# A change to a kernel

A Trainium2 kernel in raw Bass. Each change is traced through the code before it is run; then its result is given, and at the end why.

## The inputs

From the reference program:

~~~python
kernel_name = 'mk_xattn_ffn_d1_seqx_r4_3e3110'
~~~

The reference program's inputs, by name, type and shape:

~~~text
x: float32 [1, 2048, 256]
ctx_1024: float32 [1, 1601, 256]
L0_xattn_Wq: float32 [256, 256]
L0_xattn_bq: float32 [256]
L0_xattn_Wk: float32 [256, 256]
L0_xattn_bk: float32 [256]
L0_xattn_Wv: float32 [256, 256]
L0_xattn_bv: float32 [256]
L0_xattn_Wo: float32 [256, 256]
L0_xattn_bo: float32 [256]
L0_ffn_W_in: float32 [256, 1024]
L0_ffn_b_in: float32 [1024]
L0_ffn_W_out: float32 [1024, 256]
L0_ffn_b_out: float32 [256]
~~~

## The kernel

This version passes the check below. Parts that the changes do not touch are left out, as marked.

~~~python
import concourse.bass as bass
from concourse import mybir
from contextlib import ExitStack
import numpy as np
T = 2048
TC = 1601
D = 256
FF = 1024
NA, NB = 128, 16
NS, NG, NJ = 64, 16, 4
NM = 32
TOPK = int(2 * np.log(T))
AF = TC // NB
def shape_tables():
# ... lines 15 to 23 left out
    for s in range(NS):
        for m in range(NM):
# ... lines 26 to 28 left out
            elif k == 0:
                f, w, part, src = (T // 2) * part, 1, 0, 0
# ... lines 31 to 75 left out
def build(nc, x, ctx_in, wqT, wkT, wvT, wo, winT, wout, cols, rows, tab, out, at):
    f32, bf16, f16 = mybir.dt.float32, mybir.dt.bfloat16, mybir.dt.float16
    ALU, ACT, AX = mybir.AluOpType, mybir.ActivationFunctionType, mybir.AxisListType
    MAGIC = 12582912.0
# ... lines 80 to 82 left out
    with es:
        SL = 4096
        arena = es.enter_context(nc.sbuf_tensor("arena", [128, 9 * SL], f32))
        def slot(n, cols=SL, skip=0):
            return arena[:, n * SL + skip:n * SL + skip + cols]
        xs = slot(0)
# ... lines 89 to 91 left out
        BU = slot(4, 2048).rearrange("p (g c) -> p g c", g=NG)
        NM_ = slot(4, 2048, 2048).rearrange("p (g c) -> p g c", g=NG)
        ct = slot(5)
# ... lines 95 to 97 left out
        H = arena[:, 1 * SL:5 * SL].rearrange("p (f t) -> p f t", f=8)
        Hhi = arena[:, 6 * SL:8 * SL].bitcast(f16).rearrange("p (f t) -> p f t", f=8)
        Hlo5 = slot(5).bitcast(f16).rearrange("p (f t) -> p f t", f=4)
        Hlo8 = slot(8).bitcast(f16).rearrange("p (f t) -> p f t", f=4)
        yhi = slot(5, 2048).bitcast(bf16).rearrange("p (h t) -> p h t", h=2)
        ylo = slot(5, 2048, 2048).bitcast(bf16).rearrange("p (h t) -> p h t", h=2)
        def sb(name, shape, dt=f32):
            return es.enter_context(nc.sbuf_tensor(name, shape, dt))
# ... lines 106 to 110 left out
        wqT_s, wkT_s, wvT_s, wo_s = (slot(6, 512, 512 * i).rearrange("p (h n) -> p h n", h=2) for i in range(4))
        wqk, wvo = sb("wqk", [128, 2, D]), sb("wvo", [128, 2, D])
        wqbk = sb("wqbk", [128, D])
        bvo = sb("bvo", [128, D])
        bkb = slot(6, 256, 2048).rearrange("p (h n) -> p h n", h=2)
        bvb = slot(6, 256, 2304).rearrange("p (h n) -> p h n", h=2)
        winq = sb("winq", [128, 2, FF], bf16)
        woutq = sb("woutq", [128, 8, D], f16)
        colv = sb("colv", [128, 14])
        rowv = sb("rowv", [128, 2 * D])
        scr = sb("scr", [128, 4, 1024])
        scr16 = scr[:].rearrange("p n c -> p (n c)").bitcast(mybir.dt.int16)\
# ... lines 123 to 131 left out
        sm = sb("sm", [128, 704])
        sq = [0]
# ... lines 134 to 140 stand in the diff
        sd, rs, nt, nmr = small(16), small(16), small(16), small(16)
        warm = small(2)
        ab, mean, ex, wn, eq, pre, gone = (small(16) for _ in range(7))
# ... lines 144 to 151 left out
        rf, hrf, wg, rwg = small(8), small(8), small(1), small(1)
        ss1, ss2 = small(8), small(8)
        ym, hm, am, yb, hb = small(4), small(17), small(1), small(1), small(1)
        ysc, hsc, sc1, sc2 = small(1), small(1), small(8), small(1)
        a1, a2, a3 = small(1, 1), small(1, 1), small(1, 1)
        ones = sb("ones", [128, 128])
        inv = sb("inv", [1, 128])
        identb = sb("identb", [128, 128], bf16)
        ps = es.enter_context(nc.psum_tensor("ps", [128, 8, 512], f32))
        def sem(name):
            return es.enter_context(nc.semaphore(name))
        names = ("ld_F ld_wqk ld_x ld_tab ld_wv ld_win ld_wout ld_col ld_row "
                 "pe dve_link act_link pool_const bu_ready xb_ready x2b_ready nz_ready "
                 "xh_a xh_d qt_ready wqk_ready qc_ready bkb_ready qb_ready ownq_ready qbs_ready wvo_ready bvo_ready bvb_ready gram_a gram_d ab_ready own_ready "
                 "ins_ready mean_ready cand_ready v16_ready ex_ready zr_ready eq_ready wn_ready "
# ... lines 167 to 203 stand in the diff
            "QB2": lambda i: [(S["qbs_ready"], 1)],
            "XD": lambda i: [(S["xt_a" if i % 2 == 0 else "xt_d"], i // 2 + 1)],
            "QP": lambda i: [(S["qt_ready"], i + 1)],
# ... lines 207 to 227 left out
            "M1": lambda i: [(S["h_ready"], i + 1)],
            "HM1": lambda i: [(S["ha_ready"], 1)],
            "HM2": lambda i: [(S["hsc_ready"], 1)],
# ... lines 231 to 246 stand in the diff
        block = es.enter_context(nc.Block())
        @block.sync
        def _(sp):
            c3 = ctx_in[0, 0:AF * NB, :].rearrange("(a b) d -> a b d", b=NB)
            cs = cx.rearrange("p (b d) -> p b d", b=NB)
            sp.dma_start(tb("F"), tab[:, at["F"][0]:at["F"][1]]).then_inc(S["ld_F"], 16)
# ... lines 253 to 264 stand in the diff
            sp.dma_start(rowv[:], rows[0:1, :].to_broadcast([128, 2 * D])).then_inc(S["ld_row"], 16)
            sp.dma_start(wraw[:, 0:2048].rearrange("p (f d) -> p f d", f=8),
# ... lines 267 to 271 left out
            for i in range(8):
                sp.wait_ge(S["os_a" if i % 2 == 0 else "os_d"], i // 2 + 1)
                for g in (2 * i, 2 * i + 1) if i % 2 else (2 * i,):
# ... lines 275 to 291 stand in the diff
            pool.wait_ge(S["ld_tab"], 16)
            g.tensor_copy(identb[:], tb("I")).then_inc(S["identb_ready"], 1)
            pool.wait_ge(S["identb_ready"], 1)
# ... lines 295 to 298 left out
            pool.wait_ge(S["xh_a"], 2)
            pool.wait_ge(S["xh_d"], 2)
            pool.wait_ge(S["ld_row"], 16)
            x3 = xs.rearrange("p (b d) -> p b d", b=NB)
            g.tensor_tensor(x3, x3, rowv[:, 0:D].unsqueeze(1).to_broadcast([128, NB, D]), ALU.add).then_inc(S["xb_ready"], 1)
            pool.wait_ge(S["xb_ready"], 1)
            for i in range(0, 8, 2):
                pool.wait_ge(S["os_a"], i // 2 + 1)
# ... lines 307 to 312 stand in the diff
            v = buf[:, h * 2048:(h + 1) * 2048].rearrange("p (s b r) -> p b s r", b=NB, r=2)
            return v[:, 4 * bq:4 * bq + 4]
        @block.scalar
        def _(act):
            a = nc.scalar
            linked = [0]
            def link(ins_):
                linked[0] += 1
# ... lines 321 to 355 stand in the diff
                filled(act, "QP", i)
                dst = qt[:, h * 2048 + c * 512:h * 2048 + c * 512 + 512]
                src = bank("QP", i)
                if c == 0:
                    a.activation(dst[:, 0:32:2], src[:, 0:32:2], ACT.Identity, bias=bqk[:, h:h + 1])
                    a.copy(dst[:, 1:32:2], src[:, 1:32:2])
# ... lines 362 to 367 stand in the diff
                    q = slice(32 * j, 32 * j + 32)
                    ins_ = a.copy(gram[q, 4 * i:4 * i + 4, :],
                                  bank("GR", i).rearrange("p (g c) -> p g c", g=4)[q, :, q])
                ins_.then_inc(S["gram_a"], 1)
            for i in range(2):
                filled(act, "WB", i)
                a.copy(winq[:, i, :], bank("WB", i).bitcast(bf16)).then_inc(S["winq_ready"], 1)
# ... lines 375 to 378 left out
            a.activation(ex, mean, ACT.Exp, bias=negmx).then_inc(S["ex_ready"], 1)
            def vcopy(*units):
                for i in units:
                    filled(act, "VF", i)
                    a.copy(xt[:, 512 * i:512 * i + 512], bank("VF", i)).then_inc(S["vv_ready"], 1)
            def place(h):
                act.wait_ge(S["nm_c"], h + 1)
# ... lines 386 to 390 left out
                ins_.then_inc(S["nm_a"], 1)
# ... lines 392 to 395 left out
            vcopy(6, 7)
# ... lines 397 to 409 stand in the diff
            def x2_copy(*units):
# ... lines 411 to 429 stand in the diff
            transposed(2)
            transposed(3)
            a.activation(warm[:, 1:2], one, ACT.Gelu)
            act.wait_ge(S["yq_scale"], 1)
            act.wait_ge(S["yt_ready"], 8)
            yt3 = qt.rearrange("p (h t) -> p h t", h=2)
            for c in range(4):
                a.mul(yhi[:, :, 512 * c:512 * c + 512], yt3[:, :, 512 * c:512 * c + 512], ysc)\
                 .then_inc(S["yhi_ready"], 1)
            act.wait_ge(S["ysc_ready"], 1)
            for n in range(32):
                c, f = n // 8, n % 8
                filled(act, "M1", n)
                a.activation(H[:, f, 512 * c:512 * c + 512], bank("M1", n), ACT.Gelu,
# ... lines 444 to 460 stand in the diff
                    rounded(n + 1)
        @block.vector
        def _(dve):
            v = nc.vector
            linked = [0]
            def link(ins_):
                linked[0] += 1
                ins_.then_inc(S["dve_link"], 1)
                dve.wait_ge(S["dve_link"], linked[0])
            x3 = xs.rearrange("p (b d) -> p b d", b=NB)
            xh3 = xh.rearrange("p (b d) -> p b d", b=NB)
            def vproj(i):
                filled(dve, "VP", i)
                for k in range(2):
                    gg = 2 * i + k
                    ins_ = v.scalar_tensor_tensor(out=xh[:, 256 * gg:256 * gg + 256], in0=bvo[:],
                                                  scalar=tb("IND")[:, gg:gg + 1],
                                                  in1=bank("VP", i)[:, 256 * k:256 * k + 256],
                                                  op0=ALU.mult, op1=ALU.add)
                ins_.then_inc(S["vh_ready"], 1)
            def spread_bins(dst, src):
# ... lines 482 to 518 stand in the diff
                v.tensor_copy(spread(xt, 1, k // 2), bank("XD", k).rearrange("p (b s r) -> p b s r", b=4, r=2))\
                 .then_inc(S["xt_d"], 1)
            dve.wait_ge(S["qc_ready"], 1)
            dve.wait_ge(S["xh_a"], 2)
# ... lines 523 to 526 left out
            v.tensor_scalar(qb, qb, bqbk, None, ALU.add).then_inc(S["qb_ready"], 1)
# ... lines 528 to 540 left out
            for i in range(4):
                if i == 2:
# ... lines 543 to 545 left out
                    v.tensor_tensor(qbs, qbs, tb("INDF"), ALU.mult).then_inc(S["qbs_ready"], 1)
# ... lines 547 to 559 left out
            dve.wait_ge(S["bvo_ready"], 1)
# ... lines 561 to 564 left out
            v.tensor_reduce(ins[:], own.rearrange("s (g c) -> s c g", g=NG), AX.X, ALU.add).then_inc(S["own_ready"], 1)
# ... lines 566 to 603 left out
            for h in range(2):
# ... lines 605 to 613 left out
                v.tensor_tensor(pr1[:, gs], pr1[:, gs], pr2[:, gs], ALU.add).then_inc(S["nm_c"], 1)
                dve.wait_ge(S["nm_c"], h + 1)
# ... lines 616 to 628 left out
            for f in range(8):
                link(v.tensor_scalar(wtmp, wou3[:, f, :], ss2[:, f:f + 1], MAGIC, ALU.mult, ALU.add))
                link(v.tensor_scalar(woutq[:, f, :], wtmp, MAGIC, None, ALU.subtract))
                if f % 2:
                    filled(dve, "OO", f)
                    v.tensor_copy(cx[:, 512 * f:512 * f + 512], bank("OO", f)).then_inc(S["os_d"], 1)
            y3 = yn.rearrange("p (b d) -> p b d", b=NB)
            def statistics(k):
# ... lines 637 to 641 left out
                for b in range(4 * k, 4 * k + 4):
# ... lines 643 to 650 stand in the diff
            def largest(k):
# ... lines 652 to 667 left out
            v.reduce_max(a2, bank("AM1", 0)[0:1, 0:128], AX.X).then_inc(S["a1_ready"], 1)
            filled(dve, "AM2", 0)
            link(v.tensor_scalar(yb, bank("AM2", 0)[:, 0:1], 1e-8 / 32767.0, None, ALU.max))
            v.reciprocal(ysc, yb).then_inc(S["yq_scale"], 1)
            dve.wait_ge(S["yq_scale"], 1)
            dve.wait_ge(S["yt_ready"], 8)
            yt3 = qt.rearrange("p (h t) -> p h t", h=2)
            def y_round(c):
                v.tensor_scalar(scr[:, c, :].rearrange("p (h t) -> p h t", h=2), yt3[:, :, 512 * c:512 * c + 512],
                                ysc, MAGIC, ALU.mult, ALU.add).then_inc(S["yu_ready"], 1)
            y_round(0)
            link(v.tensor_scalar(yb, yb, 1.0 / 127.0, None, ALU.mult))
            v.tensor_scalar(sc1, wx, yb, None, ALU.mult).then_inc(S["ysc_ready"], 1)
            for c in range(4):
                if c < 3:
                    y_round(c + 1)
                dve.wait_ge(S["yhi_ready"], c + 1)
                dve.wait_ge(S["yu_ready"], c + 1)
                v.tensor_tensor(ylo[:, :, 512 * c:512 * c + 512], scr16[:, c, :].rearrange("p (h t) -> p h t", h=2),
                                yhi[:, :, 512 * c:512 * c + 512], ALU.subtract).then_inc(S["yq_ready"], 1)
            for n in range(16):
# ... lines 689 to 692 left out
                if n == 8:
# ... lines 694 to 696 left out
                    v.tensor_scalar(rf, wom, rwg, None, ALU.mult).then_inc(S["rf_ready"], 1)
# ... lines 698 to 704 left out
            v.reduce_max(a3, bank("HM1", 0)[0:1, 0:128], AX.X).then_inc(S["ha_ready"], 1)
            filled(dve, "HM2", 0)
            link(v.tensor_scalar(hb, bank("HM2", 0)[:, 0:1], 1e-8 / 32767.0, None, ALU.max))
# ... lines 708 to 732 stand in the diff
            link(v.tensor_scalar(sc2, sc2, wg, None, ALU.mult))
            dve.wait_ge(S["x2b_ready"], 1)
            for n in range(16):
# ... lines 736 to 753 stand in the diff
                bq, h = i // 2, i % 2
# ... lines 755 to 757 left out
                for k in range(4):
                    b = 4 * bq + k
                    n = AF + 1 if b < TC - AF * NB else AF
                    last = t.matmul(o[:, 128 * k:128 * k + 128], cx[0:n, 256 * b + 128 * h:256 * b + 128 * h + 128],
                                    F[0:n, :], start=True, stop=True)
                done(last)
            pe.wait_ge(S["ld_wqk"], 32)
            o = take_bank(pe, "GG", 0)
            for h in range(2):
                for k in range(2):
                    last = t.matmul(o[:, 256 * h:256 * h + 256], wqT_s[:, k, 128 * h:128 * h + 128], wkT_s[:, k, :],
# ... lines 769 to 775 left out
            for h in range(2):
                for k in range(2):
                    t.matmul(o[:, D + h:D + h + 1], wkT_s[:, k, 128 * h:128 * h + 128], colv[:, 2 + k:3 + k],
                             start=(k == 0), stop=(k == 1))
# ... lines 780 to 797 stand in the diff
                    for k in range(2):
                        c0 = 2048 * k + 128 * (2 * i + m)
# ... lines 800 to 807 stand in the diff
                if h == 0:
                    pe.wait_ge(S["xh_a" if bq % 2 else "xh_d"], bq // 2 + 1)
                o = take_bank(pe, "XD", i)
                for k in range(4):
                    b = 4 * bq + k
# ... lines 813 to 818 stand in the diff
            for i in range(8):
                h, c = i // 4, i % 4
                o = take_bank(pe, "QP", i)
                for k in range(2):
# ... lines 823 to 828 stand in the diff
            for r in range(2):
                last = t.matmul(o[0:NS, 16 * r:16 * r + 16], tb("FS")[:, NS * r:NS * r + NS], qb, start=True, stop=True)
            done(last)
            pe.wait_ge(S["qt_ready"], 8)
            def gramian(i):
                o = take_bank(pe, "GR", i)
                for m in range(4):
                    g = 4 * i + m
                    for k in range(2):
                        c0 = 2048 * k + 128 * g
                        last = t.matmul(o[:, 128 * m:128 * m + 128], ct[:, c0:c0 + 128], qt[:, c0:c0 + 128],
                                        start=(k == 0), stop=(k == 1))
                done(last)
            def second_step(i):
                pe.wait_ge(S["gram_a"], i + 1)
                pe.wait_ge(S["gram_d"], i + 1)
# ... lines 845 to 850 stand in the diff
            o = take_bank(pe, "QB2", 0)
            done(t.matmul(o, tb("JT", NS), ownq, start=True, stop=True))
# ... lines 853 to 860 left out
            for h in range(2):
                o = take_bank(pe, "WB", h).bitcast(bf16)
                for f in range(8):
                    last = t.transpose(o[:, 128 * f:128 * f + 128], winq_t[:, f, 128 * h:128 * h + 128], identb[:])
                done(last)
            vproj(0)
            pe.wait_ge(S["ab_ready"], 1)
            o = take_bank(pe, "IN", 0)
            done(t.matmul(o[0:NS, :], tb("J"), pr2.rearrange("p g c -> p (g c)"), start=True, stop=True))
# ... lines 870 to 873 left out
            for r in range(2):
                last = t.matmul(o[:, 0:NB], tb("FR", NS)[:, 128 * r:128 * r + 128], ins[:, r:NM:2],
# ... lines 876 to 891 left out
            for r in range(2):
                last = t.matmul(o[0:NS, 16 * r:16 * r + 16], tb("FS")[:, NS * r:NS * r + NS], wn, start=True, stop=True)
# ... lines 894 to 899 left out
            for i in range(8):
                pe.wait_ge(S["vh_ready"], i + 1)
                o = take_bank(pe, "VF", i)
                for m in range(2):
                    g = 2 * i + m
                    last = t.matmul(o[:, 256 * m:256 * m + 256], BU[:, g, :], xh[:, 256 * g:256 * g + 256],
                                    start=True, stop=True)
                done(last)
            def open_sums(lo, hi):
# ... lines 909 to 915 stand in the diff
                pe.wait_ge(S["nm_ready"], i // 4 + 1)
                pe.wait_ge(S["nm_a"], i // 4 + 1)
                o = take_bank(pe, "OO", i)
                for m in range(2):
                    g = 2 * i + m
# ... lines 921 to 927 stand in the diff
                pe.wait_ge(spec_sw[i], 16)
            for i in range(8):
                done(t.matmul(bank("IV", i), tb("FT"), ct[:, 512 * i:512 * i + 512], start=False, stop=True))
            for i in range(8):
# ... lines 932 to 934 left out
                for h in range(2):
                    for m in range(2):
                        b = 2 * i + m
# ... lines 938 to 952 stand in the diff
                    done(t.transpose(o[0:1, 0:128], wg, tb("I")))
                if n == 16:
# ... lines 955 to 992 stand in the diff
    from concourse.bass_utils import run_bass_kernel_spmd
# ... lines 994 to 1012 left out
~~~

## The check

Each version is built for the chip and then run in the instruction-level simulator with its race detector on. The run must end, and the outputs must be finite and agree with the reference within bounds. A version can fail by a data race, a semaphore race, a deadlock, NaN or inf, wrong values, a read of memory that it has not written, or a refusal by the build. The simulator fills memory that was never written with NaN and refuses most reads of bytes that still belong to an earlier tile. The race detector takes semaphore waits and drains, with what follows from them, as order. Queue order serves between TensorE's matmuls and transposes, except in the row-tile case below; on another engine it does not order a compute instruction's write after an earlier compute instruction's read, whatever the distance. It also counts as data races, when nothing orders them, two engines on one PSUM bank and 32-partition quadrant, reads included; two matmuls from different row tiles of one tiling mode into one bank and quadrant; and two Pool instructions in which different Q7 cores both read or both write the same 16 partitions, the cores being counted from each operand's start partition. A wait on an engine's compute instruction covers its earlier compute instructions. Most reads of SBUF or PSUM bytes last written under another tensor's name are refused, padding included.

## Change 1, to the kernel above

~~~diff
--- before.py
+++ after.py
@@ -134,7 +134,7 @@
         def small(n, p=128):
             sq[0] += n
             return sm[0:p, sq[0] - n:sq[0]]
-        eps, one, posM = small(1), small(1), small(1)
+        eps, one, posM, mhalf, ve = *(small(1) for _ in range(4)), small(4)
         bqk, bqbk, qb, qbs = small(2), small(1), small(16), small(16)
         st = small(96).rearrange("p (b k) -> p b k", b=NB)
         mv = small(32).rearrange("p (b k) -> p b k", b=NB)
@@ -167,37 +167,30 @@
                  "w1_ready vh_ready vv_ready w2_ready nm_ready os_a os_d x2_ready sd_ready "
                  "var_ready rs_ready y_a y_d yt_ready am_ready a1_ready ysc_ready wintq_ready winq_ready "
                  "wom_ready wg_ready rf_ready yu_ready yhi_ready yq_ready h_ready hm_ready ha_ready hsc_ready "
-                 "yq_scale hu_a hu_d nm_a nm_c hp_ready hhi_ready hq_ready o_ready out_done ct_a ct_d xt_a xt_d bq_ready identb_ready").split()
+                 "yq_scale hu_a hu_d nm_a nm_c hp_ready hhi_ready hq_ready o_ready out_done ct_ready ones_ready rs2_ready pool_chain xt_a xt_d bq_ready identb_ready").split()
         S = {n: sem(n) for n in names}
         ld_ctx = [sem(f"ld_ctx{i}") for i in range(5)]
         ld_xs = [sem(f"ld_x{i}") for i in range(4)]
         spec_in = [sem(f"spec_in{i}") for i in range(8)]
         spec_sw = [sem(f"spec_sw{i}") for i in range(4)]
         order = []
-        order += [("CD", i) for i in range(8)] + [("GG", 0), ("SM", 0), ("WVO", 0), ("BVO", 0)]
-        order += [("XD", i) for i in range(8)] + [("QP", i) for i in range(8)]
+        order += [("HT", 0)] + [("CD", i) for i in range(8)] + [("GG", 0), ("SM", 0)]
+        order += [("XD", i) for i in range(8)] + [("WVO", 0)] + [("QP", i) for i in range(8)] + [("BVO", 0)]
         order += [("QB1", 0), ("GR", 0), ("GR", 1), ("QB2", 0), ("GR", 2), ("GR", 3), ("UU", 0), ("WB", 0), ("WB", 1)]
         order += [("VP", 0), ("IN", 0), ("VP", 1), ("VP", 2), ("ME", 0), ("TM", 0), ("VP", 3), ("BC", 0)]
         order += [("VP", 4), ("EQ", 0), ("VP", 5), ("W1", 0), ("VP", 6), ("W2", 0), ("VP", 7)]
         order += [("VF", i) for i in range(8)]
-        before_iv = len(order)
         order += [("OO", i) for i in range(8)] + [("IV", i) for i in range(8)]
-        order += [("TY", i) for i in range(8)] + [("AM1", 0), ("AM2", 0)]
+        for i in range(0, 8, 2):
+            order += [("TY", i), ("TY", i + 1), ("HT", 1 + i // 2)]
+        order += [("AM1", 0), ("AM2", 0), ("HT", 5)]
         order += [("M1", i) for i in range(8)] + [("WG1", 0)] + [("M1", i) for i in range(8, 16)] + [("WG2", 0)]
-        order += [("M1", i) for i in range(16, 32)] + [("HM1", 0), ("HM2", 0)]
-        order += [("M2", i) for i in range(16)]
-        taken = order[:before_iv] + [("IV", i) for i in range(4)] + [("OO", i) for i in range(8)]
-        taken += [("IV", i) for i in range(4, 8)] + order[before_iv + 16:]
-        bank_no, previous, last_in = {}, {}, {}
-        for n, u in enumerate(taken):
-            k = {"IV": u[1], "OO": 4 + u[1] % 4}.get(u[0], n - before_iv)
-            k += before_iv
-            bank_no[u] = k % 8
-            previous[u] = last_in.get(k % 8)
-            last_in[k % 8] = u
+        order += [("M1", i) for i in range(16, 32)] + [("HT", 6), ("HM1", 0), ("HM2", 0), ("HT", 7)]
+        order += [("M2", i) for i in range(8)]
         nth = {u: n for n, u in enumerate(order)}
         emptied = {
-            "CD": lambda i: [(S["ct_a" if i % 2 == 0 else "ct_d"], i // 2 + 1)],
+            "HT": lambda i: [],
+            "CD": lambda i: [(S["ct_ready"], i + 1)],
             "GG": lambda i: [(S["wqk_ready"], 1)],
             "SM": lambda i: [(S["qc_ready"], 1)],
             "QB1": lambda i: [(S["ownq_ready"], 1)],
@@ -231,16 +224,19 @@
             "M2": lambda i: [(S["o_ready"], i + 1)],
         }
         DVE_ROUNDS = (0, 3, 6, 9, 12, 14)
+        def piece(h, n):
+            return h[:, n % 8, 1024 * (n // 8):1024 * (n // 8) + 1024]
         def rounded_by(n):
             before = sum(k <= n for k in DVE_ROUNDS)
             return (S["hu_d"], before) if n in DVE_ROUNDS else (S["hu_a"], n + 1 - before)
         def bank(stage, i):
-            return ps[:, bank_no[stage, i], :]
+            return ps[:, nth[stage, i] % 8, :]
         def filled(eng, stage, i):
             eng.wait_ge(S["pe"], nth[stage, i] + 1)
         def take_bank(pe, stage, i):
-            if previous[stage, i]:
-                prev, k = previous[stage, i]
+            n = nth[stage, i]
+            if n >= 8:
+                prev, k = order[n - 8]
                 for s, v in emptied[prev](k):
                     pe.wait_ge(s, v)
             return bank(stage, i)
@@ -253,12 +249,13 @@
             sp.dma_start(cs[AF:AF + 1, 0, :], ctx_in[0, AF * NB:TC, :]).then_inc(ld_ctx[4], 16)
             for i in range(4):
                 sp.dma_start(cs[0:AF, 4 * i:4 * i + 4, :], c3[:, 4 * i:4 * i + 4, :]).then_inc(ld_ctx[i], 16)
-            for w_s, w in ((wqT_s, wqT), (wkT_s, wkT)):
-                sp.dma_start(w_s, w.rearrange("(h p) n -> p h n", p=128)).then_inc(S["ld_wqk"], 16)
             sp.dma_start(colv[:], cols).then_inc(S["ld_col"], 16)
             x3 = x[0].rearrange("(a b) d -> a (b d)", b=NB)
             for i in range(4):
                 sp.dma_start(xs[:, 1024 * i:1024 * i + 1024], x3[:, 1024 * i:1024 * i + 1024]).then_inc(ld_xs[i], 16)
+                if i == 1:
+                    for w_s, w in ((wqT_s, wqT), (wkT_s, wkT)):
+                        sp.dma_start(w_s, w.rearrange("(h p) n -> p h n", p=128)).then_inc(S["ld_wqk"], 16)
             sp.dma_start(wvT_s, wvT.rearrange("(h p) n -> p h n", p=128)).then_inc(S["ld_wv"], 16)
             sp.dma_start(wo_s, wo.rearrange("(h p) n -> p h n", p=128)).then_inc(S["ld_wv"], 16)
             sp.dma_start(tabs[:, at["UT"][0]:NCONST], tab[:, at["UT"][0]:NCONST]).then_inc(S["ld_tab"], 16)
@@ -275,17 +272,32 @@
                     sp.dma_start(or3[8 * g:8 * g + 8], os3[:, g, :]).then_inc(spec_in[i], 16)
             o3 = out[0].rearrange("(a b) d -> a (b d)", b=NB)
             for i in range(8):
-                sp.wait_ge(S["o_ready"], 2 * i + 2)
+                sp.wait_ge(S["o_ready"], i + 1)
                 sp.dma_start(o3[:, 512 * i:512 * i + 512], xs[:, 512 * i:512 * i + 512]).then_inc(S["out_done"], 16)
             sp.wait_ge(S["out_done"], 8 * 16)
+        def reciprocal_root(e, lo, hi, chain, first):
+            r, n_, w = rs[:, lo:hi], nt[:, lo:hi], mv[:, lo:hi, 1]
+            chain(first)
+            chain(e.scalar_tensor_tensor(out=n_, in0=w, scalar=1e-5, in1=r, op0=ALU.add, op1=ALU.mult))
+            chain(e.scalar_tensor_tensor(out=n_, in0=n_, scalar=-0.5, in1=r, op0=ALU.mult, op1=ALU.mult))
+            chain(e.scalar_tensor_tensor(out=r, in0=n_, scalar=1.5, in1=r, op0=ALU.add, op1=ALU.mult))
+            return e.scalar_tensor_tensor(out=nmr[:, lo:hi], in0=mv[:, lo:hi, 0], scalar=-1.0, in1=r,
+                                          op0=ALU.mult, op1=ALU.mult)
         @block.gpsimd
         def _(pool):
             g = nc.gpsimd
-            g.memset(ones[:], 1.0)
+            chained = [0]
+            def chain(ins_):
+                chained[0] += 1
+                ins_.then_inc(S["pool_chain"], 1)
+                pool.wait_ge(S["pool_chain"], chained[0])
+            g.memset(ones[:], 1.0).then_inc(S["ones_ready"], 1)
+            pool.wait_ge(S["ones_ready"], 1)
             g.memset(one, 1.0)
             g.memset(inv[:], 1.0 / 32767.0)
             g.memset(posM, MAGIC)
             g.memset(eps, 1e-5)
+            g.memset(mhalf, -0.5)
             g.memset(BU, 0.0).then_inc(S["pool_const"], 1)
             g.memset(NM_, 0.0).then_inc(S["nz_ready"], 1)
             pool.wait_ge(S["nz_ready"], 1)
@@ -307,6 +319,18 @@
                 gg = 2 * i + 1
                 g.dma_start(ct[8 * gg:8 * gg + 8, :].rearrange("p (b c) -> p b c", b=NB),
                             cx.rearrange("p (g c) -> p g c", g=NG)[:, gg, :]).then_inc(spec_sw[i // 2], 16)
+            for k in range(3):
+                pool.wait_ge(S["var_ready"], 3 + k)
+                q = slice(4 * k, 4 * k + 4)
+                chain(g.tensor_scalar(ve, mv[:, q, 1], 1e-5, None, ALU.add))
+                chain(g.tensor_tensor(rs[:, q], ve, mhalf.to_broadcast([128, 4]), ALU.pow))
+                chain(g.tensor_tensor(nt[:, q], rs[:, q], rs[:, q], ALU.mult))
+                chain(g.tensor_tensor(nt[:, q], nt[:, q], ve, ALU.mult))
+                chain(g.tensor_scalar(nt[:, q], nt[:, q], -0.5, 1.5, ALU.mult, ALU.add))
+                chain(g.tensor_tensor(rs[:, q], rs[:, q], nt[:, q], ALU.mult))
+                chain(g.tensor_tensor(nmr[:, q], mv[:, q, 0], rs[:, q], ALU.mult))
+                g.tensor_scalar(nmr[:, q], nmr[:, q], -1.0, None, ALU.mult).then_inc(S["rs2_ready"], 1)
+                pool.wait_ge(S["rs2_ready"], k + 1)
             pool.wait_ge(S["yq_ready"], 4)
             g.tensor_tensor(x3, x3, rowv[:, D:2 * D].unsqueeze(1).to_broadcast([128, NB, D]), ALU.add).then_inc(S["x2b_ready"], 1)
         def spread(buf, h, bq):
@@ -321,35 +345,32 @@
                 ins_.then_inc(S["act_link"], 1)
                 act.wait_ge(S["act_link"], linked[0])
             act.wait_ge(S["pool_const"], 1)
-            for i in range(0, 8, 2):
+            for i in range(8):
                 filled(act, "CD", i)
-                a.copy(spread(ct, 0, i // 2), bank("CD", i).rearrange("p (b s r) -> p b s r", b=4, r=2)).then_inc(S["ct_a"], 1)
+                a.copy(spread(ct, i % 2, i // 2), bank("CD", i).rearrange("p (b s r) -> p b s r", b=4, r=2)).then_inc(S["ct_ready"], 1)
             x3 = xs.rearrange("p (b d) -> p b d", b=NB)
             xh3 = xh.rearrange("p (b d) -> p b d", b=NB)
             y3 = yn.rearrange("p (b d) -> p b d", b=NB)
-            act.wait_ge(S["var_ready"], 1)
-            a.activation(sd[:, 0:8], mv[:, 0:8, 1], ACT.Sqrt, bias=eps).then_inc(S["sd_ready"], 1)
+            def normalise_x(k):
+                act.wait_ge(S["var_ready"], k + 1)
+                a.activation(sd[:, 8 * k:8 * k + 8], mv[:, 8 * k:8 * k + 8, 1], ACT.Sqrt, bias=eps).then_inc(S["sd_ready"], 1)
+                act.wait_ge(S["rs_ready"], k + 1)
+                for b in range(8 * k + 4, 8 * k + 8):
+                    ins_ = a.activation(xh3[:, b, :], x3[:, b, :], ACT.Identity, bias=nmr[:, b:b + 1], scale=rs[:, b:b + 1])
+                ins_.then_inc(S["xh_a"], 1)
+            normalise_x(0)
             filled(act, "GG", 0)
             a.copy(wqk[:].rearrange("p h n -> p (h n)"), bank("GG", 0)).then_inc(S["wqk_ready"], 1)
             filled(act, "SM", 0)
             link(a.copy(wqbk[:], bank("SM", 0)[:, 0:D]))
             link(a.copy(bqbk, bank("SM", 0)[:, D + 2:D + 3]))
             a.mul(bqk, bank("SM", 0)[:, D:D + 2], float(NA)).then_inc(S["qc_ready"], 1)
-            filled(act, "WVO", 0)
-            a.copy(wvo[:].rearrange("p h n -> p (h n)"), bank("WVO", 0)).then_inc(S["wvo_ready"], 1)
-            filled(act, "BVO", 0)
-            a.copy(bvo[:], bank("BVO", 0)[:, 0:D]).then_inc(S["bvo_ready"], 1)
-            for k in range(2):
-                if k == 1:
-                    act.wait_ge(S["var_ready"], 2)
-                    a.activation(sd[:, 8:16], mv[:, 8:16, 1], ACT.Sqrt, bias=eps).then_inc(S["sd_ready"], 1)
-                act.wait_ge(S["rs_ready"], k + 1)
-                for b in range(8 * k + 4, 8 * k + 8):
-                    ins_ = a.activation(xh3[:, b, :], x3[:, b, :], ACT.Identity, bias=nmr[:, b:b + 1], scale=rs[:, b:b + 1])
-                ins_.then_inc(S["xh_a"], 1)
+            normalise_x(1)
             for i in range(0, 8, 2):
                 filled(act, "XD", i)
                 a.copy(spread(xt, 0, i // 2), bank("XD", i).rearrange("p (b s r) -> p b s r", b=4, r=2)).then_inc(S["xt_a"], 1)
+            filled(act, "WVO", 0)
+            a.copy(wvo[:].rearrange("p h n -> p (h n)"), bank("WVO", 0)).then_inc(S["wvo_ready"], 1)
             act.wait_ge(S["qc_ready"], 1)
             for i in range(8):
                 h, c = i // 4, i % 4
@@ -362,6 +383,8 @@
                     a.copy(dst[:, 32:512], src[:, 32:512]).then_inc(S["qt_ready"], 1)
                 else:
                     a.copy(dst, src).then_inc(S["qt_ready"], 1)
+            filled(act, "BVO", 0)
+            a.copy(bvo[:], bank("BVO", 0)[:, 0:D]).then_inc(S["bvo_ready"], 1)
             for i in range(4):
                 filled(act, "GR", i)
                 for j in (0, 1):
@@ -397,13 +420,14 @@
             for i in range(0, 8, 2):
                 filled(act, "OO", i)
                 a.copy(cx[:, 512 * i:512 * i + 512], bank("OO", i)).then_inc(S["os_a"], 1)
+            a.activation(warm[:, 0:1], one, ACT.Sqrt)
             def transposed(k):
                 for i in (2 * k, 2 * k + 1):
                     filled(act, "TY", i)
                     a.copy(qt.rearrange("p (h t) -> p h t", h=2)[:, :, 256 * i:256 * i + 256],
                            bank("TY", i).rearrange("p (h t) -> p h t", h=2)).then_inc(S["yt_ready"], 1)
             def normalise(k):
-                act.wait_ge(S["rs_ready"], k + 3)
+                act.wait_ge(*(S["rs2_ready"], k + 1) if k < 3 else (S["rs_ready"], 3))
                 for b in (4 * k, 4 * k + 1):
                     ins_ = a.activation(y3[:, b, :], x3[:, b, :], ACT.Identity, bias=nmr[:, b:b + 1], scale=rs[:, b:b + 1])
                 ins_.then_inc(S["y_a"], 1)
@@ -411,19 +435,16 @@
                 for i in units:
                     filled(act, "IV", i)
                     a.copy(xs[:, 512 * i:512 * i + 512], bank("IV", i)).then_inc(S["x2_ready"], 1)
-            def deviation(k):
-                act.wait_ge(S["var_ready"], k + 3)
-                a.activation(sd[:, 4 * k:4 * k + 4], mv[:, 4 * k:4 * k + 4, 1], ACT.Sqrt, bias=eps).then_inc(S["sd_ready"], 1)
+            def deviation():
+                act.wait_ge(S["var_ready"], 6)
+                a.activation(sd[:, 12:16], mv[:, 12:16, 1], ACT.Sqrt, bias=eps).then_inc(S["sd_ready"], 1)
             x2_copy(0, 1, 2, 3)
-            deviation(0)
             x2_copy(4, 5)
-            deviation(1)
             normalise(0)
             x2_copy(6, 7)
-            deviation(2)
             normalise(1)
             transposed(0)
-            deviation(3)
+            deviation()
             normalise(2)
             transposed(1)
             normalise(3)
@@ -444,17 +465,12 @@
                              bias=colv[:, 6 + f:7 + f], scale=sc1[:, f:f + 1]).then_inc(S["h_ready"], 1)
             act.wait_ge(S["hsc_ready"], 1)
             def rounded(n):
-                c, f = n // 4, 2 * (n % 4)
                 if n >= 4:
                     act.wait_ge(S["hq_ready"], n - 3)
-                a.activation(scr[:, n % 4, :].rearrange("p (f t) -> p f t", f=2), H[:, f:f + 2, 512 * c:512 * c + 512],
+                a.activation(scr[:, n % 4, :], piece(H, n),
                              ACT.Identity, bias=posM, scale=hsc).then_inc(S["hu_a"], 1)
             def high(n):
-                c, f = n // 4, 2 * (n % 4)
-                for k in range(2):
-                    ins_ = a.mul(Hhi[:, f + k, 512 * c:512 * c + 512], H[:, f + k, 512 * c:512 * c + 512],
-                                 hrf[:, f + k:f + k + 1])
-                ins_.then_inc(S["hhi_ready"], 1)
+                a.mul(piece(Hhi, n), piece(H, n), hrf[:, n % 8:n % 8 + 1]).then_inc(S["hhi_ready"], 1)
             for n in range(16):
                 high(n)
                 if n < 15 and n + 1 not in DVE_ROUNDS:
@@ -482,37 +498,30 @@
                 return v.tensor_tensor(dst.rearrange("s (g b r) -> s g b r", g=NG, r=2),
                                        src[0:NS, 0:NM].rearrange("s (r b) -> s b r", r=2).unsqueeze(1).to_broadcast([NS, NG, NB, 2]),
                                        tb("G", NS).unsqueeze(2).unsqueeze(3).to_broadcast([NS, NG, NB, 2]), ALU.mult)
-            def newton(lo, hi):
-                r, n_, w = rs[:, lo:hi], nt[:, lo:hi], mv[:, lo:hi, 1]
-                link(v.reciprocal(r, sd[:, lo:hi]))
-                link(v.scalar_tensor_tensor(out=n_, in0=w, scalar=1e-5, in1=r, op0=ALU.add, op1=ALU.mult))
-                link(v.scalar_tensor_tensor(out=n_, in0=n_, scalar=-0.5, in1=r, op0=ALU.mult, op1=ALU.mult))
-                link(v.scalar_tensor_tensor(out=r, in0=n_, scalar=1.5, in1=r, op0=ALU.add, op1=ALU.mult))
-                v.scalar_tensor_tensor(out=nmr[:, lo:hi], in0=mv[:, lo:hi, 0], scalar=-1.0, in1=r,
-                                       op0=ALU.mult, op1=ALU.mult).then_inc(S["rs_ready"], 1)
             def normalise_x(k):
                 dve.wait_ge(S["sd_ready"], k + 1)
-                newton(8 * k, 8 * k + 8)
+                reciprocal_root(v, 8 * k, 8 * k + 8, link, v.reciprocal(rs[:, 8 * k:8 * k + 8], sd[:, 8 * k:8 * k + 8])).then_inc(S["rs_ready"], 1)
                 for b in range(8 * k, 8 * k + 4):
                     ins_ = v.tensor_scalar(xh3[:, b, :], x3[:, b, :], mv[:, b, 0:1], rs[:, b:b + 1], ALU.subtract, ALU.mult)
                 ins_.then_inc(S["xh_d"], 1)
             dve.wait_ge(S["ld_col"], 16)
             v.tensor_copy(bkb, colv[:, 0:2].unsqueeze(2).to_broadcast([128, 2, 128])).then_inc(S["bkb_ready"], 1)
             v.tensor_copy(bvb, colv[:, 4:6].unsqueeze(2).to_broadcast([128, 2, 128])).then_inc(S["bvb_ready"], 1)
-            for i in range(4):
-                filled(dve, "CD", 2 * i + 1)
-                v.tensor_copy(spread(ct, 1, i), bank("CD", 2 * i + 1).rearrange("p (b s r) -> p b s r", b=4, r=2))\
-                 .then_inc(S["ct_d"], 1)
-                dve.wait_ge(ld_xs[i], 16)
-                for b in range(4 * i, 4 * i + 4):
-                    ins_ = v.bn_stats(st[:, b, :], x3[:, b, :])
-                if i % 2:
-                    link(ins_)
-                    for b in range(4 * i - 4, 4 * i + 4):
-                        ins_ = v.bn_aggr(mv[:, b, :], st[:, b, :])
-                    ins_.then_inc(S["var_ready"], 1)
+            def statistics_x(*chunks):
+                for i in chunks:
+                    dve.wait_ge(ld_xs[i], 16)
+                    for b in range(4 * i, 4 * i + 4):
+                        ins_ = v.bn_stats(st[:, b, :], x3[:, b, :])
+                    if i % 2:
+                        link(ins_)
+                        for b in range(4 * i - 4, 4 * i + 4):
+                            ins_ = v.bn_aggr(mv[:, b, :], st[:, b, :])
+                        ins_.then_inc(S["var_ready"], 1)
+            statistics_x(0, 1, 2)
+            dve.wait_ge(S["var_ready"], 1)
+            normalise_x(0)
+            statistics_x(3)
             dve.wait_ge(S["var_ready"], 2)
-            normalise_x(0)
             normalise_x(1)
             for k in range(1, 8, 2):
                 filled(dve, "XD", k)
@@ -643,8 +652,12 @@
                     ins_ = v.bn_aggr(mv[:, b, :], st[:, b, :])
                 ins_.then_inc(S["var_ready"], 1)
             def normalise(k):
-                dve.wait_ge(S["sd_ready"], 3 + k)
-                newton(4 * k, 4 * k + 4)
+                if k < 3:
+                    dve.wait_ge(S["rs2_ready"], k + 1)
+                else:
+                    dve.wait_ge(S["sd_ready"], 3)
+                    reciprocal_root(v, 4 * k, 4 * k + 4, link, v.reciprocal(rs[:, 4 * k:4 * k + 4], sd[:, 4 * k:4 * k + 4])).then_inc(S["rs_ready"], 1)
+                    dve.wait_ge(S["rs_ready"], 3)
                 for b in (4 * k + 2, 4 * k + 3):
                     ins_ = v.tensor_scalar(y3[:, b, :], x3[:, b, :], mv[:, b, 0:1], rs[:, b:b + 1], ALU.subtract, ALU.mult)
                 ins_.then_inc(S["y_d"], 1)
@@ -708,25 +721,20 @@
             link(v.reciprocal(hsc, hb))
             v.tensor_scalar(hrf, rf, hsc, None, ALU.mult).then_inc(S["hsc_ready"], 1)
             def rounded(n):
-                c, f = n // 4, 2 * (n % 4)
                 if n >= 4:
                     dve.wait_ge(S["hq_ready"], n - 3)
-                v.tensor_scalar(scr[:, n % 4, :].rearrange("p (f t) -> p f t", f=2), H[:, f:f + 2, 512 * c:512 * c + 512],
-                                hsc, MAGIC, ALU.mult, ALU.add).then_inc(S["hu_d"], 1)
+                v.tensor_scalar(scr[:, n % 4, :], piece(H, n), hsc, MAGIC, ALU.mult, ALU.add).then_inc(S["hu_d"], 1)
             def low(n):
-                c, f = n // 4, 2 * (n % 4)
+                f = n % 8
                 dve.wait_ge(S["hhi_ready"], n + 1)
                 dve.wait_ge(*rounded_by(n))
-                part = (Hlo5 if f < 4 else Hlo8)[:, f % 4:f % 4 + 2, 512 * c:512 * c + 512]
-                for k in range(2):
-                    ins_ = v.scalar_tensor_tensor(out=part[:, k, :], in0=scr16[:, n % 4, 512 * k:512 * k + 512],
-                                                  scalar=rf[:, f + k:f + k + 1], in1=Hhi[:, f + k, 512 * c:512 * c + 512],
-                                                  op0=ALU.mult, op1=ALU.subtract)
-                ins_.then_inc(S["hq_ready"], 1)
-            def final(b):
-                filled(dve, "M2", b)
-                v.scalar_tensor_tensor(out=xs[:, 256 * b:256 * b + 256], in0=bank("M2", b)[:, 0:256], scalar=sc2,
-                                       in1=xs[:, 256 * b:256 * b + 256], op0=ALU.mult, op1=ALU.add)\
+                part = (Hlo5 if f < 4 else Hlo8)[:, f % 4, 1024 * (n // 8):1024 * (n // 8) + 1024]
+                v.scalar_tensor_tensor(out=part, in0=scr16[:, n % 4, :], scalar=rf[:, f:f + 1], in1=piece(Hhi, n),
+                                       op0=ALU.mult, op1=ALU.subtract).then_inc(S["hq_ready"], 1)
+            def final(i):
+                filled(dve, "M2", i)
+                v.scalar_tensor_tensor(out=xs[:, 512 * i:512 * i + 512], in0=bank("M2", i), scalar=sc2,
+                                       in1=xs[:, 512 * i:512 * i + 512], op0=ALU.mult, op1=ALU.add)\
                  .then_inc(S["o_ready"], 1)
             rounded(0)
             link(v.tensor_scalar(sc2, hb, 1.0 / 127.0, None, ALU.mult))
@@ -736,18 +744,23 @@
                 if n + 1 in DVE_ROUNDS:
                     rounded(n + 1)
                 low(n)
-                if n >= 6 and n % 4 >= 2:
-                    b = 4 * (n // 4 - 1) + 2 * (n % 4 - 2)
-                    final(b)
-                    final(b + 1)
-            for b in range(12, 16):
-                final(b)
+                if n in (11, 12, 13, 14):
+                    final(n - 11)
+            for i in range(4, 8):
+                final(i)
         @block.tensor
         def _(pe):
             t = nc.tensor
             F = tb("F")
             def done(ins_):
                 ins_.then_inc(S["pe"], 1)
+            def keep_clock(i, n):
+                o = take_bank(pe, "HT", i)
+                for _ in range(n):
+                    last = t.matmul(o[:, 0:256], ones[:].bitcast(bf16)[:, 0:128], ones[:].bitcast(bf16), start=True, stop=True)
+                done(last)
+            pe.wait_ge(S["ones_ready"], 1)
+            keep_clock(0, 18)
             pe.wait_ge(S["ld_F"], 16)
             pe.wait_ge(ld_ctx[4], 16)
             for i in range(8):
@@ -780,18 +793,6 @@
             for k in range(2):
                 last = t.matmul(o[:, D + 2:D + 3], bkb[:, k, :], colv[:, 2 + k:3 + k], start=(k == 0), stop=(k == 1))
             done(last)
-            pe.wait_ge(S["ld_wv"], 32)
-            o = take_bank(pe, "WVO", 0)
-            for h in range(2):
-                for k in range(2):
-                    last = t.matmul(o[:, 256 * h:256 * h + 256], wvT_s[:, k, 128 * h:128 * h + 128], wo_s[:, k, :],
-                                    start=(k == 0), stop=(k == 1))
-            done(last)
-            pe.wait_ge(S["bvb_ready"], 1)
-            o = take_bank(pe, "BVO", 0)
-            for k in range(2):
-                last = t.matmul(o[:, 0:D], bvb[:, k, :], wo_s[:, k, :], start=(k == 0), stop=(k == 1))
-            done(last)
             def vproj(i):
                 o = take_bank(pe, "VP", i)
                 for m in range(2):
@@ -800,8 +801,6 @@
                         last = t.matmul(o[:, 256 * m:256 * m + 256], ct[:, c0:c0 + 128], wvo[:, k, :],
                                         start=(k == 0), stop=(k == 1))
                 done(last)
-            pe.wait_ge(S["ct_a"], 4)
-            pe.wait_ge(S["ct_d"], 4)
             pe.wait_ge(S["wvo_ready"], 1)
             for i in range(8):
                 bq, h = i // 2, i % 2
@@ -813,6 +812,13 @@
                     last = t.matmul(o[:, 128 * k:128 * k + 128], xh[:, 256 * b + 128 * h:256 * b + 128 * h + 128],
                                     F, start=True, stop=True)
                 done(last)
+            pe.wait_ge(S["ld_wv"], 32)
+            o = take_bank(pe, "WVO", 0)
+            for h in range(2):
+                for k in range(2):
+                    last = t.matmul(o[:, 256 * h:256 * h + 256], wvT_s[:, k, 128 * h:128 * h + 128], wo_s[:, k, :],
+                                    start=(k == 0), stop=(k == 1))
+            done(last)
             pe.wait_ge(S["wqk_ready"], 1)
             pe.wait_ge(S["xt_a"], 4)
             pe.wait_ge(S["xt_d"], 4)
@@ -823,6 +829,11 @@
                     last = t.matmul(o, wqk[:, k, 128 * h:128 * h + 128], xt[:, 2048 * k + 512 * c:2048 * k + 512 * c + 512],
                                     start=(k == 0), stop=(k == 1))
                 done(last)
+            pe.wait_ge(S["bvb_ready"], 1)
+            o = take_bank(pe, "BVO", 0)
+            for k in range(2):
+                last = t.matmul(o[:, 0:D], bvb[:, k, :], wo_s[:, k, :], start=(k == 0), stop=(k == 1))
+            done(last)
             pe.wait_ge(S["ld_tab"], 16)
             pe.wait_ge(S["qb_ready"], 1)
             o = take_bank(pe, "QB1", 0)
@@ -845,6 +856,7 @@
                 for g in range(4 * i, 4 * i + 4):
                     last = t.matmul(bank("UU", 0)[:, 32 * g:32 * g + 32], BU[:, g, :], gram[:, g, :], start=True, stop=True)
                 return last
+            pe.wait_ge(S["ct_ready"], 8)
             gramian(0)
             gramian(1)
             pe.wait_ge(S["ownq_ready"], 1)
@@ -909,7 +921,6 @@
                 pe.wait_ge(S["xb_ready"], 1)
                 for i in range(lo, hi):
                     t.matmul(take_bank(pe, "IV", i), tb("I"), xs[:, 512 * i:512 * i + 512], start=True, stop=False)
-            open_sums(0, 4)
             pe.wait_ge(S["nz_ready"], 1)
             for i in range(8):
                 pe.wait_ge(S["vv_ready"], i + 1)
@@ -921,7 +932,7 @@
                     last = t.matmul(o[:, 256 * m:256 * m + 256], NM_[:, g, :], xt[:, 256 * g:256 * g + 256],
                                     start=True, stop=True)
                 done(last)
-            open_sums(4, 8)
+            open_sums(0, 8)
             for i in range(8):
                 pe.wait_ge(spec_in[i], 32 if i % 2 else 16)
             for i in range(4):
@@ -938,15 +949,31 @@
                         last = t.transpose(o[:, 256 * h + 128 * m:256 * h + 128 * m + 128],
                                            yn[:, 256 * b + 128 * h:256 * b + 128 * h + 128], tb("I"))
                 done(last)
+                if i % 2:
+                    keep_clock(1 + i // 2, 8 if i < 7 else 2)
             pe.wait_ge(S["am_ready"], 1)
             o = take_bank(pe, "AM1", 0)
             done(t.transpose(o[0:1, 0:128], am, tb("I")))
             pe.wait_ge(S["a1_ready"], 1)
             o = take_bank(pe, "AM2", 0)
             done(t.matmul(o[:, 0:1], inv[:], a2, start=True, stop=True))
+            keep_clock(5, 8)
             pe.wait_ge(S["winq_ready"], 2)
-            for n in range(0, 32, 4):
-                c, f = n // 8, n % 8
+            def hidden_units(n, count, c, f):
+                o = [take_bank(pe, "M1", n + k) for k in range(count)]
+                pe.wait_ge(S["yhi_ready"], c + 1)
+                for k in range(count):
+                    for h in range(2):
+                        fs = slice(128 * (f + k), 128 * (f + k) + 128)
+                        t.matmul(o[k], winq[:, h, fs], yhi[:, h, 512 * c:512 * c + 512], start=(h == 0), stop=False)
+                pe.wait_ge(S["yq_ready"], c + 1)
+                for k in range(count):
+                    for h in range(2):
+                        fs = slice(128 * (f + k), 128 * (f + k) + 128)
+                        last = t.matmul(o[k], winq[:, h, fs], ylo[:, h, 512 * c:512 * c + 512], start=False, stop=(h == 1))
+                    done(last)
+            hidden_units(0, 4, 0, 0)
+            for n in range(4, 32):
                 if n == 8:
                     pe.wait_ge(S["wom_ready"], 1)
                     o = take_bank(pe, "WG1", 0)
@@ -955,38 +982,26 @@
                     pe.wait_ge(S["wg_ready"], 1)
                     o = take_bank(pe, "WG2", 0)
                     done(t.matmul(o[:, 0:1], ones[0:1, :], a1, start=True, stop=True))
-                o = [take_bank(pe, "M1", n + k) for k in range(4)]
-                pe.wait_ge(S["yhi_ready"], c + 1)
-                for k in range(4):
-                    for h in range(2):
-                        fs = slice(128 * (f + k), 128 * (f + k) + 128)
-                        t.matmul(o[k], winq[:, h, fs], yhi[:, h, 512 * c:512 * c + 512], start=(h == 0), stop=False)
-                pe.wait_ge(S["yq_ready"], c + 1)
-                for k in range(4):
-                    for h in range(2):
-                        fs = slice(128 * (f + k), 128 * (f + k) + 128)
-                        last = t.matmul(o[k], winq[:, h, fs], ylo[:, h, 512 * c:512 * c + 512], start=False, stop=(h == 1))
-                    done(last)
+                hidden_units(n, 1, n // 8, n % 8)
+            keep_clock(6, 16)
             pe.wait_ge(S["hm_ready"], 1)
             o = take_bank(pe, "HM1", 0)
             done(t.transpose(o[0:1, 0:128], am, tb("I")))
             pe.wait_ge(S["ha_ready"], 1)
             o = take_bank(pe, "HM2", 0)
             done(t.matmul(o[:, 0:1], inv[:], a3, start=True, stop=True))
-            for c in range(4):
+            keep_clock(7, 8)
+            for c in range(2):
                 o = [take_bank(pe, "M2", 4 * c + k) for k in range(4)]
                 for f in range(8):
-                    low = (Hlo5 if f < 4 else Hlo8)[:, f % 4]
-                    pe.wait_ge(S["hhi_ready"], 4 * c + f // 2 + 1)
-                    for k in range(4):
-                        t0 = 128 * (4 * c + k)
-                        t.matmul(o[k][:, 0:256], Hhi[:, f, t0:t0 + 128], woutq[:, f, :], start=(f == 0), stop=False)
-                    pe.wait_ge(S["hq_ready"], 4 * c + f // 2 + 1)
-                    for k in range(4):
-                        t0 = 128 * (4 * c + k)
-                        last = t.matmul(o[k][:, 0:256], low[:, t0:t0 + 128], woutq[:, f, :], start=False, stop=(f == 7))
-                        if f == 7:
-                            done(last)
+                    for part, ready in ((Hhi[:, f], S["hhi_ready"]), ((Hlo5 if f < 4 else Hlo8)[:, f % 4], S["hq_ready"])):
+                        pe.wait_ge(ready, 8 * c + f + 1)
+                        for k in range(8):
+                            t0 = 128 * (8 * c + k)
+                            last = t.matmul(o[k // 2][:, 256 * (k % 2):256 * (k % 2) + 256], part[:, t0:t0 + 128], woutq[:, f, :],
+                                            start=(f == 0 and ready is S["hhi_ready"]), stop=(f == 7 and ready is S["hq_ready"]))
+                            if k % 2 and f == 7 and ready is S["hq_ready"]:
+                                done(last)
 def kernel(x, ctx_1024, L0_xattn_Wq, L0_xattn_bq, L0_xattn_Wk, L0_xattn_bk, L0_xattn_Wv, L0_xattn_bv,
            L0_xattn_Wo, L0_xattn_bo, L0_ffn_W_in, L0_ffn_b_in, L0_ffn_W_out, L0_ffn_b_out):
     import concourse.bacc as bacc
~~~

### Trace

1. The diff in its order.
 - Small columns: `mhalf` (1) and `ve` (4) added in `sm`.
 - Names: `ct_a`/`ct_d` replaced by `ct_ready`; `ones_ready`, `rs2_ready`, `pool_chain` new.
 - `order`: new `HT` units, WVO moved behind XD, BVO behind QP, OO before IV, M2 cut to 8; banks become `nth % 8`.
 - Helpers: `piece`, `bank`, `take_bank` simplified.
 - SP: `wqT`/`wkT` loads moved behind x chunk 1; the output waits become `i + 1`.
 - `reciprocal_root` shared; Pool computes rs/nmr for k = 0..2 with `ALU.pow`.
 - ACT: all CD copies, `normalise_x` function, WVO and BVO copies moved, Sqrt warm-up, `deviation` only for the last quarter, `rounded`/`high` on 1024-wide pieces.
 - DVE: `normalise_x(0)` before the last statistics chunk, final on 512 columns, low on one f.
 - PE: `keep_clock`, WVO and BVO blocks moved, ct waits moved to GR, `open_sums(0, 8)`, M1 one unit at a time after the first four, M2 with two blocks a bank.

2. Small columns. `*(small(1) for _ in range(4)), small(4)` gives five values for five names. The total in `sm` (704) cannot be formed, since lines 144 to 151 are left out. Growth is 5 columns.

3. Bank order and counts. `order` starts HT0 (0), CD 1..8, GG 9, SM 10, XD 11..18, WVO 19, QP 20..27, BVO 28. Does the PE program emit `done` in that sequence? HT0, CD, GG, SM, then XD, WVO, QP, BVO: the issue sequence agrees. `HT` keys run 0..7 without repetition: 0, then 1..4 between TY pairs, 5, 6, 7. CD 7 has n = 8 and follows HT0 in bank 0; `emptied["HT"]` is an empty list, and both writers are TensorE with full 128-row operands, so queue order serves. An HT unit itself waits for the reader of its predecessor. That closes the bank reuse.

4. HT operands. `ones` is [128,128] f32, so its bf16 view has 256 columns; the moving operand is 256 wide and the output `o[:, 0:256]` f32 fits one bank. Pool writes `ones` under `ones_ready`, and PE waits for 1 before the first read. The values are 0 and 1.0 halves, hence finite. Closed.

5. ACT's start. CD 0..7 are copied with `ct_ready` rising to 8. Then `normalise_x(0)` waits `var_ready` 1 and `rs_ready` 1. DVE runs `statistics_x(0, 1, 2)`; chunk 1 increments `var_ready` to 1, then `normalise_x(0)` on DVE waits `sd_ready` 1, which ACT gives after its Sqrt. DVE reaches `rs_ready` 1 through `reciprocal_root`. Does DVE wait for something ACT has not yet done? Chunks 0..2 need only `ld_xs`. So this pair closes. `statistics_x(3)` then gives `var_ready` 2, and the second round is alike.

6. The weight loads. `ld_wqk` reaches 32 from two DMAs after x chunk 1; PE waits `ld_wqk` 32 before GG. SP's sequence has no earlier wait among the printed lines, so GG runs, then SM, which needs `bkb_ready` from DVE's opening copies (its wait lies in lines 769 to 775, left out). After SM the `pe` semaphore stands at 11: HT0, eight CDs, GG, SM.

7. The moved WVO block. In the old program the block `o = take_bank(pe, "WVO", 0)` stood before `def vproj(i)`. Below that def, at the level of the PE body, stood `pe.wait_ge(S["ct_a"], 4)`, `pe.wait_ge(S["ct_d"], 4)` and `pe.wait_ge(S["wvo_ready"], 1)`, followed by `for i in range(8): bq, h = i // 2, i % 2`, the XD loop. The diff removes the two ct waits. What becomes of the third? It is a context line: `pe.wait_ge(S["wvo_ready"], 1)` stays directly before the XD loop. Its indentation is that of the loop, not of the body of `vproj`, so it executes once, here.

8. Who meets that wait? `wvo_ready` is incremented by `a.copy(wvo[:]..., bank("WVO", 0)).then_inc(S["wvo_ready"], 1)`, on ACT, behind `filled(act, "WVO", 0)`, which is `pe >= nth + 1 = 20`. The `pe` count reaches 20 only when the WVO matmuls are done, and these now follow the XD loop: `pe.wait_ge(S["ld_wv"], 32)`, then `take_bank(pe, "WVO", 0)`. PE issues in program order and its wait is not passed, so the WVO matmuls stand behind the very wait they must satisfy. ACT also stands earlier: after `normalise_x(1)` it executes `filled(act, "XD", 0)`, needing `pe >= 12`, while `pe` is 11.

9. Could another increment release it? Among printed lines `wvo_ready` has one producer, whose data is bank WVO; a second producer would be pointless for a semaphore that marks `wvo` as written. So PE waits for `wvo_ready` 1, ACT waits for `pe` 12, DVE at `filled(dve, "XD", 1)` waits for `pe` 13. Nothing moves. This holds on every schedule, and the block stops before any output is written.

10. Is a race or a refusal met before that? The CD spread by ACT alone writes `ct` after `pool_const`; GR's reads come later under `ct_ready` 8. `sd`, `rs` and `nmr` pass through semaphores, and `xh` halves are written by ACT and DVE in separate b ranges. HT, CD, GG and SM banks are each awaited. No race shows in this part. As for the build, `ALU.pow` with `mhalf.to_broadcast([128, 4])` on Pool is the least usual operand; the Trainium skill does not say that GpSimd refuses it, and all its operands are SBUF.

11. Later places, for completeness. M2: for `f == 0` on the Hhi pass, k = 0 issues `start=True` on columns 0:256 of a bank, then k = 1 issues `start=True` on columns 256:512 of the same bank. The Trainium skill's PSUM page says that a first matmul clears the written bits of the whole 2 KiB bank on its quadrants. The low pass at f = 0 for k = 0 would then overwrite, losing the Hhi f = 0 term in even blocks. On a chip that would be a wrong-value fault, but it lies far behind the stalled wait. M1 units keep one group a bank, and `open_sums(0, 8)` also has one group a bank.

12. Weighing. Two faults stand: a cycle between PE's retained `wvo_ready` wait and the WVO matmuls moved behind it, certain on every schedule and met near the start; and the two open groups a bank in M2, certain too but met only at the end. The first comes first, so the forecast is a deadlock with PE stopped before XD 0, `pe` at 11.

Verdict before the run: it deadlocks (chance of passing: 2 in 100).

### Result

The version deadlocked.

~~~text
DeadlockException: Deadlock detected!
simulate(): machine quiescent with 14 timeline(s) still parked — deadlock:
  Core 0: ACT waits for PE, PE waits for ACT.
  Core 0: ACT is stuck at I-239 (TensorCopy, kernel.py:371): pe (Sem109) is 11 and must be >= 12. PE I-1112 (Matmult, kernel.py:812) would add 1, but comes 4 instructions after I-1108, where PE is stuck; 126 more instructions would add to it.
  Core 0: PE is stuck at I-1108 (EventSemaphore, just before kernel.py:812): wvo_ready (Sem126) is 0 and must be >= 1. ACT I-247 (TensorCopy, kernel.py:373) would add 1, but comes 
~~~

## Trying a fix

Steps 7 and 8 found it: PE I-1108 holds on `wvo_ready` 0 of 1, ACT I-239 on `pe` 11 of 12; the message is cut in ACT I-247's line. The wait belongs before `vproj(0)`. Step 11's lost `f == 0` term in `M2` needs one start per bank.

~~~diff
--- before.py
+++ after.py
@@ -802,5 +802,4 @@
                                         start=(k == 0), stop=(k == 1))
                 done(last)
-            pe.wait_ge(S["wvo_ready"], 1)
             for i in range(8):
                 bq, h = i // 2, i % 2
@@ -876,4 +875,5 @@
                     last = t.transpose(o[:, 128 * f:128 * f + 128], winq_t[:, f, 128 * h:128 * h + 128], identb[:])
                 done(last)
+            pe.wait_ge(S["wvo_ready"], 1)
             vproj(0)
             pe.wait_ge(S["ab_ready"], 1)
@@ -1000,5 +1000,5 @@
                             t0 = 128 * (8 * c + k)
                             last = t.matmul(o[k // 2][:, 256 * (k % 2):256 * (k % 2) + 256], part[:, t0:t0 + 128], woutq[:, f, :],
-                                            start=(f == 0 and ready is S["hhi_ready"]), stop=(f == 7 and ready is S["hq_ready"]))
+                                            start=(f == 0 and k % 2 == 0 and ready is S["hhi_ready"]), stop=(f == 7 and ready is S["hq_ready"]))
                             if k % 2 and f == 7 and ready is S["hq_ready"]:
                                 done(last)
~~~

XD and WVO can now issue before any wait for `wvo_ready`, and `vproj(0)` still waits for the copy. In M2 the even block clears the bank's bits once; the odd block overwrites its clear columns, and all later passes add. No count changes. Left-out code could still hide a fault: arena space reused under the later `BVO` reads, the order of the DVE statistics, or `ALU.pow` on Pool. Passing is the likelier outcome. Chance of passing: 72 in 100.

The patched version stopped with an error in the simulator.

~~~text
RuntimeError: I-1957: start=False matmul into ps outside an open accumulation group in that PSUM bank (none started, already stopped, or the data belongs to another group): missing start=True?
~~~

### A second try, on top of the first

The first fault is gone: the run got past the `wvo_ready` wait. The first patch's other edit fell short. The message refuses a `start=False` matmul into `ps` where no group is open. It names no line, but the `M2` loop fits: after that edit an odd block k writes columns 256:512 only with `start=False`. The old line gave both blocks `start=True`, which by step 11 clears the even block's bits while its sum is open. A repair has to give every block its own start, yet never two open sums in one bank. Running the four even blocks through all 16 passes to their stop, then the four odd blocks, supplies both and keeps two blocks a bank.

~~~diff
--- before.py
+++ after.py
@@ -994,13 +994,14 @@
             for c in range(2):
                 o = [take_bank(pe, "M2", 4 * c + k) for k in range(4)]
-                for f in range(8):
-                    for part, ready in ((Hhi[:, f], S["hhi_ready"]), ((Hlo5 if f < 4 else Hlo8)[:, f % 4], S["hq_ready"])):
-                        pe.wait_ge(ready, 8 * c + f + 1)
-                        for k in range(8):
-                            t0 = 128 * (8 * c + k)
-                            last = t.matmul(o[k // 2][:, 256 * (k % 2):256 * (k % 2) + 256], part[:, t0:t0 + 128], woutq[:, f, :],
-                                            start=(f == 0 and k % 2 == 0 and ready is S["hhi_ready"]), stop=(f == 7 and ready is S["hq_ready"]))
-                            if k % 2 and f == 7 and ready is S["hq_ready"]:
-                                done(last)
+                for m in range(2):
+                    for f in range(8):
+                        for part, ready in ((Hhi[:, f], S["hhi_ready"]), ((Hlo5 if f < 4 else Hlo8)[:, f % 4], S["hq_ready"])):
+                            pe.wait_ge(ready, 8 * c + f + 1)
+                            for k in range(4):
+                                t0 = 128 * (8 * c + 2 * k + m)
+                                last = t.matmul(o[k][:, 256 * m:256 * m + 256], part[:, t0:t0 + 128], woutq[:, f, :],
+                                                start=(f == 0 and ready is S["hhi_ready"]), stop=(f == 7 and ready is S["hq_ready"]))
+                                if m and f == 7 and ready is S["hq_ready"]:
+                                    done(last)
 def kernel(x, ctx_1024, L0_xattn_Wq, L0_xattn_bq, L0_xattn_Wk, L0_xattn_bk, L0_xattn_Wv, L0_xattn_bv,
            L0_xattn_Wo, L0_xattn_bo, L0_ffn_W_in, L0_ffn_b_in, L0_ffn_W_out, L0_ffn_b_out):
~~~

Each block now starts and stops its own sum, and a bank's odd block starts only after its even block has stopped; that start clears bits, not data. Four `done` calls per c remain, in bank order, after both halves, so `final(i)` keeps its counts. The repeated waits are already met and cannot block. What could still fail lies earlier or in left-out lines: the values from `ALU.pow` on Pool, say. Passing is likely. Chance of passing: 82 in 100.

The patched version passed the check.

The run confirms both patches together, not on a chip, and no run tests the `M2` hunk alone. Both faults are cured, but with more order than needed: odd blocks begin only after `hq_ready` reaches `8 * c + 8`, so their overlap with that half's rounding is given up. "give every block its own start" is false: by the PSUM page one start per bank suffices on disjoint columns, and with one stop as well the bank's group stays open throughout. The first patch lacked the latter, since the even block's `stop` at `f == 7` still preceded the odd block's last matmul.

## Why change 1 failed

An engine's stream does not pass its own wait; this comes from the code and the message. A chip would hang too; the debugging page names an unsatisfiable set of semaphore waits as a usual cause. In the passing kernel WVO was computed before this wait.

The first try showed a second rule, the simulator's, as its message puts it: here a `start=False` matmul needs an open group in its bank, and here a stop closes that group. In the first patch the two blocks of a bank shared one start, but each kept its own stop. The even block's last low matmul, at `f == 7`, closed the group directly before the odd block's last matmul, which had `start=False`. The message names neither the line nor which of its three reasons applied, so that this matmul is the refused one is inferred from the code. Here sharing a bank in turns works with the start on the first matmul there and, for the simulator's group rule, the stop on the last, or with one block finished before the other starts. On a chip the stop flag has no effect by the PSUM page; there the harm in the change lies in the second start. Before the change each M2 unit had a bank to itself.

The trace in hindsight. The forecast was right. Steps 7 and 8 decided it: the wait kept as context, then its only printed producer and the count. Three details are false, and none touches the verdict. Step 3 gives both writers of bank 0 full 128-row operands, but CD 7 reads `cx[0:n, ...]` and `F[0:n, :]` with `n = AF`, which is 100; the patched version keeps that same pair of writers and passed. Step 1 lists OO before IV as a change of `order`, but that line is context; for these units the sequence in which the banks are taken changed, and so did the banks that OO takes. Step 2 left the `sm` total open; the patched version keeps it and `ALU.pow` on Pool from step 10, and both passed. SM's wait for `bkb_ready` in step 6 rested on left-out lines; `pe` at 11 shows SM finished. Step 11's second fault, two starts in one open M2 bank, was never run as the change wrote it; its rule is the PSUM page's. Step 10 says that the HT bank is awaited; it has no reader, `emptied["HT"]` is empty, and only queue order serves there, as step 3 says. The trace looked at the starts and left out the stops, which the first try left as they were. The patched version has neither trouble: a bank's even block is finished before its odd block starts.

To carry over. When a producer block is moved later on an in-order engine, check that each wait on its result left as a context line still stands behind it. When two accumulation groups come to share a PSUM bank and quadrant on disjoint columns, either finish one before the other starts, or let only the first matmul there start; for the simulator's group rule, let only the last one stop.
